# A change to a kernel

A Trainium2 kernel in raw Bass. Each change is traced through the code before it is run; then its result is given, and at the end why.

## The inputs

From the reference program:

~~~python
kernel_name = 'mk_gnn_ffn_d2_gnn_r32_921f54'
~~~

The reference program's inputs, by name, type and shape:

~~~text
x: float32 [3125, 256]
src: int32 [50000]
dst: int32 [50000]
edge_type_8: int32 [50000]
node_type_4: int32 [3125]
L0_gnn_W_qkv: float32 [256, 768]
L0_gnn_b_qkv: float32 [768]
L0_gnn_W_out: float32 [256, 256]
L0_gnn_b_out: float32 [256]
L0_ffn_gamma: float32 [256]
L0_ffn_beta: float32 [256]
L0_ffn_Wr: float32 [256, 8]
L0_ffn_br: float32 [8]
L0_ffn_W1: float32 [8, 256, 512]
L0_ffn_b1: float32 [8, 512]
L0_ffn_W2: float32 [8, 512, 256]
L0_ffn_b2: float32 [8, 256]
L1_gnn_k_linears: float32 [4, 256, 256]
L1_gnn_q_linears: float32 [4, 256, 256]
L1_gnn_v_linears: float32 [4, 256, 256]
L1_gnn_a_linears: float32 [4, 256, 256]
L1_gnn_relation_att: float32 [8, 4, 64, 64]
L1_gnn_relation_msg: float32 [8, 4, 64, 64]
L1_gnn_relation_pri: float32 [8, 4]
L1_gnn_skip: float32 [4]
L1_ffn_W_gat: float32 [256, 16]
L1_ffn_att_src: float32 [4, 4]
L1_ffn_att_dst: float32 [4, 4]
L1_ffn_b_gat: float32 [16]
L1_ffn_ln_gamma: float32 [16]
L1_ffn_ln_beta: float32 [16]
L1_ffn_W1: float32 [4, 256, 512]
L1_ffn_b1: float32 [4, 512]
L1_ffn_W2: float32 [4, 512, 256]
L1_ffn_b2: float32 [4, 256]
L1_ffn_edge_index: int32 [2, 32768]
~~~

## The kernel

This version passes the check below. Parts that the changes do not touch are left out, as marked.

~~~python
from contextlib import ExitStack, contextmanager
import numpy as np
import concourse.bass as bass
from concourse import mybir
P = 128
N, D = 3125, 256
NT = 25
NP = NT * P
GROUP = 5
E0 = 50000
ET = 392
ETP = 400
# ... lines 13 to 17 left out
Q = 4
S = U // Q
# ... lines 20 to 22 left out
H = 8
# ... lines 24 to 30 left out
    def __init__(self, eng, sem, start=0, base=None):
        self.eng, self.sem, self.n, self.base = eng, sem, start, base
# ... lines 33 to 45 left out
    def sem(self, name):
        self.nsem += 1
        self.sems.append(self.nc.alloc_semaphore(name=f"{name}_{self.nsem}"))
        return self.sems[-1]
# ... lines 50 to 56 left out
    def sb(self, ctx, name, shape, dt=F32):
        self.nsem += 1
        return ctx.enter_context(self.nc.sbuf_tensor(f"{name}_{self.nsem}", shape, dt))
# ... lines 60 to 64 left out
def bc(ap, shape):
    return ap.to_broadcast(list(shape))
# ... lines 67 to 71 left out
    k.ident = k.sb(ctx, "ident", [P, P])
# ... lines 73 to 78 left out
    k.mean = k.sb(ctx, "mean", [P, NT])
    k.rstd = k.sb(ctx, "rstd", [P, NT])
# ... lines 81 to 106 left out
    k.ntype = k.sb(ctx, "ntype", [P, NP])
# ... lines 108 to 131 left out
        pt = [k.ps(c, f"pt{i}") for i in range(4)]
        s_load, s_gload, s_const, s_v, s_cnt, s_rec, s_recd = [k.sem(x) for x in
            ("loaded", "gate_loaded", "const_done", "dve", "counts_summed", "rec_ready", "rec_stored")]
        s_step, s_got, s_tr, s_loc, s_locd = [k.sem(x) for x in ("steps_ready", "got", "turned", "loc_ready", "loc_stored")]
# ... lines 136 to 272 left out
def tile_of(t3, t, n=1):
    return t3[:, bass.ds(t, n), :].rearrange("p a b -> p (a b)")
def held(j):
    return 0 if j == 0 else 1
# ... lines 277 to 281 left out
        xn = k.sb(c, "xn", [P, GROUP, D])
        xt = k.sb(c, "xt", [P, GROUP, 2, P])
        stage = k.sb(c, "stage", [P, GROUP, 2 * D])
        pt = [k.ps(c, f"pt{i}") for i in range(2)]
        pa = [k.ps(c, f"pa{i}") for i in range(2)]
        pb = [k.ps(c, f"pb{i}") for i in range(2)]
        s_w, s_xn, s_tr, s_xt, s_mm, s_out = [k.sem(x) for x in
            ("w_loaded", "xn_ready", "turned", "xt_ready", "qkv_ready", "staged")]
# ... lines 290 to 307 left out
                def norm(i, j, first):
                    t = i * GROUP + j
                    if not first:
                        e.wait_ge(s_tr, t - GROUP + 1)
                    e.tensor_scalar(xn[:, j, :], tile_of(k.x, t), k.mean[:, bass.ds(t, 1)],
                                    k.rstd[:, bass.ds(t, 1)], ALU.subtract, ALU.mult).then_inc(s_xn, 1)
# ... lines 314 to 322 left out
                def turn(i, first):
                    for j in range(GROUP):
                        norm(i, j, first)
                    for j in range(GROUP):
                        emit(i, j, first)
# ... lines 328 to 332 left out
                def turn(i, first):
                    for j in range(GROUP):
                        t = i * GROUP + j
                        a.wait_ge(s_tr, t + 1)
                        if not first:
                            a.wait_ge(s_mm, t - GROUP + 1)
                        a.activation(xt[:, j, :, :], pt[j % 2][:, 0:256].rearrange("p (c n) -> p c n", c=2),
                                     ACT.Copy).then_inc(s_xt, 1)
# ... lines 341 to 346 left out
                def turn(i, first):
                    for j in range(GROUP):
                        t = i * GROUP + j
                        pe.wait_ge(s_xn, t + 1)
                        if not first or j >= 2:
                            pe.wait_ge(s_xt, t - held(j))
                        for c_ in range(2):
                            ins = pe.transpose(pt[j % 2][:, c_ * P:(c_ + 1) * P], xn[:, j, c_ * P:(c_ + 1) * P],
                                               k.ident[:, :])
                        ins.then_inc(s_tr, 1)
                    for j in range(GROUP):
                        t = i * GROUP + j
                        pe.wait_ge(s_xt, t + 1)
                        if not first or j >= 2:
                            pe.wait_ge(s_out, t - held(j))
                        for half, (out, lo, hi) in enumerate(((pb[j % 2][:, 0:256], 0, 256), (pa[j % 2][:, :], 256, 768))):
                            for c_ in range(2):
                                ins = pe.matmul(out, xt[:, j, c_, :], w[:, c_, lo:hi], start=(c_ == 0), stop=(c_ == 1))
                        ins.then_inc(s_mm, 1)
# ... lines 366 to 385 left out
        pq = [k.ps(c, f"pq{i}", [P, Q * D]) for i in range(2)]
        s_first, s_idx, s_hot, s_q, s_prod, s_part, s_add, s_let = [k.sem(x) for x in
            ("score_first", "idx_ready", "hot_ready", "q_picked", "product", "part_ready", "added", "fetch_let")]
# ... lines 389 to 458 left out
                def turn(i, first):
                    tiles = load(i * U)
                    for j in range(S):
                        n = i * S + j
                        pick(n, j, i)
                        if not first or j >= 1:
                            multiply(n - 1, (j - 1) % S, i + (1 if j else 0))
                        if not first or j >= 2:
                            add(n - 2, j % 2, tiles[j * Q:j * Q + Q])
                        if not first or j >= 1:
                            reduce(n - 1, (j - 1) % S)
# ... lines 470 to 480 left out
def softmax_numerators(k, score, ex, scale, vv, idx, v_d, v_idx, v_rows):
    nc, io = k.nc, k.io
    L = CG * P
    with ExitStack() as c:
# ... lines 485 to 498 left out
        pt = [k.ps(c, f"pt{i}") for i in range(7)]
# ... lines 500 to 503 left out
        s_dif, s_ex, s_exd, s_got, s_b, s_bk = [k.sem(x) for x in
# ... lines 505 to 610 left out
def edge_messages(k, ex, acc, vv, idx, v_d, v_idx, v_rows, heads):
# ... lines 612 to 614 left out
    with ExitStack() as c:
# ... lines 616 to 619 left out
        s_gap, s_first, s_idx, s_msg, s_exc, s_pick, s_mm, s_acc, s_let = [k.sem(x) for x in
            ("gap_ready", "msg_first", "idx_ready", "msg_ready", "ex_ready", "pick_ready", "summed", "added", "fetch_let")]
        s_g = [k.sem(f"rows_in{b}") for b in range(S)]
        with k.block() as block:
# ... lines 624 to 634 left out
            def _(a):
                with a.Fori(0, TURNS) as i:
                    for j in range(S):
                        n, b = i * S + j, j % 2
                        a.wait_ge(s_pick, n + 1)
                        for r in range(Q):
                            ins = a.activation(gap[:, b, r, :], k.iota[:, :], ACT.Abs,
                                               bias=k.step_neg[:, bass.ds(n * Q + r, 1)])
# ... lines 643 to 648 left out
            def _(e):
# ... lines 650 to 654 left out
                def make(n, j, i, first):
                    b = j % 2
                    e.wait_ge(s_mm, n + 1)
# ... lines 658 to 665 left out
                def next_indices(n, j):
                    e.wait_ge(s_msg, n + 1)
                    e.tensor_copy(idx[:, j, :], v_idx[:, bass.ds(n * Q + S * Q, Q)]).then_inc(s_idx, 1)
                def adds(n, b, node):
                    e.wait_ge(s_mm, n + 3)
                    for r in range(Q):
                        e.wait_ge(s_acc, n * Q + r + 1)
                        to = acc[:, bass.ds(node[r], 1), :].rearrange("p a w -> p (a w)")
                        e.tensor_tensor(to, to, pm[b * Q + r][:, 0:W], ALU.add).then_inc(s_acc, 1)
                def turn(i, first):
                    node = load(i * U + (LAG - Q))
                    for j in range(S):
                        n = i * S + j
                        make(n, j, i, first)
                        if not first or j:
                            adds(n - 1, (j - 1) % 2, node[j * Q:j * Q + Q])
                        next_indices(n, j)
                load = registers(k, e, k.step_block, NT - 1, "node")
                turn(0, True)
                with e.Fori(1, TURNS) as i:
# ... lines 686 to 690 left out
            def _(pe):
                def turn(i, first):
                    for j in range(S):
                        n, b = i * S + j, j % 2
                        pe.wait_ge(s_pick, n + 3)
                        pe.wait_ge(s_exc, n + 1)
                        pe.wait_ge(s_msg, n + 1)
                        if not first or j >= 2:
                            pe.wait_ge(s_acc, n * Q - (Q - 1))
                        for r in range(Q):
                            ins = pe.matmul(pm[b * Q + r][:, 0:W], pick[:, b, r, :], msg[:, b, r, :], start=True,
                                            stop=True)
                        ins.then_inc(s_mm, 1)
                turn(0, True)
                with pe.Fori(1, TURNS) as i:
                    turn(i, False)
def reciprocal_sums(k, e, s_v, acc, rden):
    done = Chain(e, s_v)
    done(e.tensor_scalar(rden[:, :, :], acc[:, :, D:], 1e-30, None, ALU.max))
    done(e.reciprocal(rden[:, :, :], rden[:, :, :]))
def finish0(k, acc):
    nc, io = k.nc, k.io
    with ExitStack() as c:
        w = k.sb(c, "wout", [P, 2, D])
        b = k.sb(c, "bout", [P, D])
        rden = k.sb(c, "rden", [P, NT, H])
        hn = k.sb(c, "hn", [P, GROUP, D])
        xn = k.sb(c, "xn", [P, GROUP, D])
        xt = k.sb(c, "xt", [P, GROUP, 2, P])
        pt = [k.ps(c, f"pt{i}") for i in range(2)]
        py = [k.ps(c, f"py{i}") for i in range(2)]
        neg = k.sb(c, "neg", [P, NP // 4], BF)
        s_neg, s_cleared = k.sem("neg_ready"), k.sem("mask_cleared")
        s_w, s_v, s_a, s_b, s_hn, s_tr, s_xt, s_mm, s_y, s_x = [k.sem(x) for x in
            ("w_loaded", "dve", "normed", "scaled", "h_ready", "turned", "xt_ready", "product", "biased", "x_ready")]
        with k.block() as block:
            @block.sync
            def _(sp):
# ... lines 729 to 732 left out
                for t in range(NT):
                    sp.dma_start(clear[t], bc(neg[:, :].unsqueeze(1), (P, 4, NP // 4))).then_inc(s_cleared, 16)
                sp.wait_ge(s_cleared, 16 * NT)
            @block.vector
            def _(e):
# ... lines 738 to 766 stand in the diff
                def turn(i, first):
                    for j in range(GROUP):
                        t = i * GROUP + j
                        a.wait_ge(s_tr, t + 1)
                        if not first:
                            a.wait_ge(s_mm, t - GROUP + 1)
                        a.activation(xt[:, j, :, :], pt[j % 2][:, 0:256].rearrange("p (c n) -> p c n", c=2),
                                     ACT.Copy).then_inc(s_xt, 1)
                turn(0, True)
                with a.Fori(1, NT // GROUP) as i:
                    turn(i, False)
# ... lines 778 to 804 stand in the diff
    with k.block() as block:
        @block.vector
        def _(e):
            with e.Fori(0, NT // GROUP) as i:
                for j in range(GROUP):
                    t = i * GROUP + j
                    e.tensor_scalar(tile_of(out, t), tile_of(x, t), k.mean[:, bass.ds(t, 1)],
                                    k.rstd[:, bass.ds(t, 1)], ALU.subtract, ALU.mult).then_inc(s_v, 1)
            e.wait_ge(s_v, NT)
def columns(k, x, xnt, router, w_router, R, affine):
    nc, io = k.nc, k.io
    with ExitStack() as c:
        wr = k.sb(c, "wr", [P, 2, R])
        gb = k.sb(c, "gb", [P, 2, 2])
        xn = k.sb(c, "xn", [P, GROUP, D])
# ... lines 820 to 827 stand in the diff
            def _(sp):
                sp.dma_start(wr[:, :, :], io[w_router].rearrange("(c p) n -> p c n", p=P)).then_inc(s_w, 16)
                if affine:
                    for n, name in enumerate(affine):
# ... lines 832 to 852 stand in the diff
                def turn(i, first):
                    for j in range(GROUP):
                        t = i * GROUP + j
                        a.wait_ge(s_tr, t + 1)
                        if not first:
# ... lines 858 to 869 stand in the diff
                    turn(i, False)
# ... lines 871 to 888 stand in the diff
                        for h in range(2):
# ... lines 890 to 898 stand in the diff
        b = k.sb(c, "b", [P, E])
        work = k.sb(c, "work", [P, NT, E])
# ... lines 901 to 905 left out
        s_b, s_v, s_d, s_e = [k.sem(x) for x in ("b_loaded", "dve", "gap_ready", "exp_ready")]
        wide = lambda a: bc(a[:, :].unsqueeze(2), (P, NT, E))
        iota = bc(k.iota[:, 0:E].unsqueeze(1), (P, NT, E))
        with k.block() as block:
            if b_router:
                @block.sync
                def _(sp):
                    sp.dma_start(b[:, :], row_bc(io[b_router], P)).then_inc(s_b, 16)
            @block.vector
            def _(e):
                done = Chain(e, s_v)
                if b_router:
                    e.wait_ge(s_b, 16)
                    done(e.tensor_tensor(score[:, :, :], score[:, :, :], bc(b[:, :].unsqueeze(1), (P, NT, E)), ALU.add))
                done(e.tensor_copy(work[:, :, :], score[:, :, :]))
                for n in range(2):
# ... lines 922 to 925 left out
                    done(e.tensor_tensor(one[n][:, :, :], cand[:, :, :], wide(pick), ALU.is_equal))
# ... lines 927 to 929 left out
                done(e.tensor_tensor(m[1][:, :], m[1][:, :], m[0][:, :], ALU.subtract))
# ... lines 931 to 942 left out
def mark_mask(k, block, c):
# ... lines 944 to 947 left out
    def _(g):
# ... lines 949 to 958 left out
        with g.Fori(0, GT // 2 - 1) as i:
            for b in range(2):
                g.wait_ge(s_mark, i * 32 + 16 * b + 16)
                scatter(1 - b)
                g.tensor_copy(idx[:, b:b + 1], k.mask_pos[:, bass.ds(i * 2 + b + 2, 1)]).then_inc(s_i, 1)
# ... lines 964 to 967 left out
def experts(k, xnt, gate, E):
# ... lines 969 to 972 left out
    with ExitStack() as c:
# ... lines 974 to 980 left out
        py = [k.ps(c, f"py{i}") for i in range(2)]
        s_w, s_h, s_g, s_y, s_b, s_x = [k.sem(x) for x in
            ("w_loaded", "hidden", "gelu_ready", "product", "biased", "x_ready")]
        with k.block() as block:
# ... lines 985 to 993 left out
            def _(pe):
                pe.wait_ge(s_w, 64)
                def hidden(i, n, first):
                    if not first:
                        pe.wait_ge(s_g, i * E + n - 1)
                    for f in range(FC):
                        for h in range(2):
                            ins = pe.matmul(ph[n % 2][:, f * P:(f + 1) * P], w1[:, n, h, f * P:(f + 1) * P],
                                            xnt[:, h, bass.ds(i * P, P)], start=(h == 0), stop=(h == 1))
                    ins.then_inc(s_h, 1)
                def output(i, n, first):
                    pe.wait_ge(s_g, i * E + n + 1)
                    if not first:
                        pe.wait_ge(s_b, i * E + n - 1)
# ... lines 1008 to 1011 left out
                def turn(i, first):
                    hidden(i, 0, first)
                    for n in range(E):
                        if n + 1 < E:
                            hidden(i, n + 1, first and n + 1 < 2)
                        output(i, n, first and n < 2)
                turn(0, True)
                with pe.Fori(1, NT) as i:
                    turn(i, False)
            @block.scalar
            def _(a):
                a.wait_ge(s_w, 64)
                def turn(i, first):
                    for n in range(E):
                        a.wait_ge(s_h, i * E + n + 1)
                        if not (first and n < 2):
                            a.wait_ge(s_y, i * E + n - 1)
                        for f in range(FC):
                            ins = a.activation(ht[:, n % 2, f, :], ph[n % 2][:, f * P:(f + 1) * P], ACT.Gelu,
                                               bias=b1s[:, n, f:f + 1])
                        ins.then_inc(s_g, 1)
                turn(0, True)
                with a.Fori(1, NT) as i:
                    turn(i, False)
            @block.vector
            def _(e):
                e.wait_ge(s_w, 64)
                e.sem_inc(s_x, 1)
                with e.Fori(0, NT) as i:
                    for n in range(E):
                        e.wait_ge(s_y, i * E + n + 1)
                        e.tensor_tensor(y[:, n % 2, :], py[n % 2][:, 0:D], b2s[:, n, :], ALU.add).then_inc(s_b, 1)
                        e.wait_ge(s_b, i * E + n + 1)
                        e.wait_ge(s_x, i * E + n + 1)
                        e.scalar_tensor_tensor(tile_of(k.x, i), y[:, n % 2, :],
                                               tile_of(gate, i)[:, n:n + 1], tile_of(k.x, i),
                                               ALU.mult, ALU.add).then_inc(s_x, 1)
                e.wait_ge(s_x, NT * E + 1)
def project1(k, qres):
    nc, io = k.nc, k.io
    T, R = 4, 8
    with ExitStack() as c:
        w = k.sb(c, "wkvq", [P, 3, T, 2, D])
# ... lines 1055 to 1061 stand in the diff
        pk = k.ps(c, "pk")
        pq = k.ps(c, "pq")
        po = [k.ps(c, f"po{i}") for i in range(4)]
        s_w, s_blk, s_v, s_xn, s_tr, s_xm, s_kv, s_q, s_kvt, s_qs = [k.sem(x) for x in
            ("w_loaded", "rel_loaded", "dve", "xn_ready", "turned", "masked", "kv_ready", "q_ready",
             "kvt_ready", "q_kept")]
        s_o, s_od, s_oa, s_rel = [k.sem(x) for x in ("out_ready", "out_kept_dve", "out_kept_act", "rel_scaled")]
        s_st = [k.sem(f"stored{j}") for j in range(2)]
        kv_to = [x.rearrange("(t p r) d -> p t (r d)", p=P, r=R) for x in (k.kr_d, k.vr_d)]
        with k.block() as block:
            @block.sync
            def _(sp):
                for n, name in enumerate(("k_linears", "v_linears", "q_linears")):
                    sp.dma_start(w[:, n, :, :, :], io[name].rearrange("t (c p) o -> p t c o", p=P)).then_inc(s_w, 16)
                sp.dma_start(pri[:, :, :].rearrange("p r h -> p (r h)"), row_bc(io["pri"], P)).then_inc(s_w, 16)
                for n, name in enumerate(("att_t", "msg")):
# ... lines 1078 to 1080 left out
                def turn(i, first):
                    for j in range(GROUP):
                        t = i * GROUP + j
                        sp.wait_ge(s_od, (t + 1) * 4)
                        sp.wait_ge(s_oa, (t + 1) * 4)
                        for n in range(2):
                            sp.dma_start(kv_to[n][:, bass.ds(t, 1), :].rearrange("p a f -> p (a f)"),
                                         stage[:, j % 2, n, :, :].rearrange("p r d -> p (r d)")
                                         ).then_inc(s_st[j % 2], 16)
                with sp.Fori(0, NT // GROUP) as i:
# ... lines 1091 to 1093 left out
            def free_stage(eng, i, j, first):
                uses = (3, 2)[j % 2]
                if not first or j >= 2:
# ... lines 1097 to 1103 stand in the diff
            @block.vector
            def _(e):
                done = Chain(e, s_v)
                e.wait_ge(s_w, 64)
                e.wait_ge(s_blk, 16 * 8)
                done(e.tensor_scalar(pri[:, :, :], pri[:, :, :], 0.125, None, ALU.mult))
                for h in range(4):
                    o = (h % 2) * 64
# ... lines 1112 to 1142 stand in the diff
                    for j in range(GROUP):
                        t = i * GROUP + j
                        free_stage(a, i, j, first)
                        a.wait_ge(s_kv, t + 1)
                        a.activation(kvt[:, j % 2, :, :], pk[:, :].rearrange("p (m n) -> p m n", m=4),
                                     ACT.Copy).then_inc(s_kvt, 1)
                        a.wait_ge(s_q, t + 1)
                        a.activation(tile_of(qres, t), pq[:, 0:D], ACT.Copy).then_inc(s_qs, 1)
                        for m in range(1, 8, 2):
                            a.wait_ge(s_o, t * 8 + m + 1)
                            a.activation(stage_head(j, m), po[m % 4][:, :].rearrange("p (r d) -> p r d", r=R),
                                         ACT.Copy).then_inc(s_oa, 1)
                turn(0, True)
                with a.Fori(1, NT // GROUP) as i:
                    turn(i, False)
            @block.tensor
# ... lines 1159 to 1166 stand in the diff
                    for h in range(2):
# ... lines 1168 to 1179 stand in the diff
                            pe.wait_ge(s_qs, t)
                        for m in range(4):
                            for n in range(T):
# ... lines 1183 to 1210 stand in the diff
    with ExitStack() as c:
        w = k.sb(c, "wa", [P, T, 2, D])
        skip = k.sb(c, "skip", [P, T])
        rden = k.sb(c, "rden", [P, NT, H])
        hn = k.sb(c, "hn", [P, GROUP, D])
        xm = k.sb(c, "xm", [P, GROUP, T, 2, P])
        pt = [k.ps(c, f"pt{i}") for i in range(2)]
        py = [k.ps(c, f"py{i}") for i in range(2)]
        s_w, s_v, s_sig, s_wr, s_hn, s_tr, s_xm, s_mm, s_x = [k.sem(x) for x in
            ("w_loaded", "dve", "sigmoid", "w_ready", "h_ready", "turned", "masked", "product", "x_ready")]
        with k.block() as block:
# ... lines 1222 to 1230 left out
            def _(e):
                done = Chain(e, s_v)
                reciprocal_sums(k, e, k.sem("sums"), acc, rden)
                e.wait_ge(s_w, 32)
                e.wait_ge(s_sig, 1)
# ... lines 1236 to 1283 stand in the diff
                        for n in range(T):
                            for h in range(2):
# ... lines 1286 to 1294 stand in the diff
    nc, io = k.nc, k.io
    E, F = 4, 512
    FC = F // P
    B = 8
    with ExitStack() as c:
# ... lines 1300 to 1303 left out
        mask = k.sb(c, "mask", [P, 2, NP], BF)
# ... lines 1305 to 1314 left out
        pt = [k.ps(c, f"pt{i}") for i in range(4)]
        ph = [k.ps(c, f"ph{i}") for i in range(2)]
        py = [k.ps(c, f"py{i}") for i in range(2)]
        s_w, s_v, s_t, s_tk, s_row, s_all, s_mx, s_cp = [k.sem(x) for x in
            ("w_loaded", "dve", "turned", "row_kept", "row_ready", "row_spread", "maxima", "maxima_kept")]
# ... lines 1320 to 1334 left out
        with k.block() as block:
            @block.sync
            def _(sp):
# ... lines 1338 to 1341 left out
                for j in range(2):
                    sp.dma_start(mask[:, j, :], rows[:, j, :]).then_inc(s_m[j], 16)
# ... lines 1344 to 1362 left out
            def _(g):
# ... lines 1364 to 1366 left out
                def fetch(n, b, i):
                    g.wait_ge(s_rk, n + 1)
                    g.tensor_copy(idx[:, b, :], k.gpair[:, bass.ds(n * B, B), 1]).then_inc(s_idx, 1)
# ... lines 1370 to 1375 left out
                def keep(n, b, turns):
                    g.wait_ge(s_rows[b], turns * (16 * B))
                    g.tensor_copy(rs_all[:, bass.ds(n * B, B), :], rs[:, b, :, :]).then_inc(s_rk, 1)
# ... lines 1379 to 1431 left out
            def _(a):
# ... lines 1433 to 1442 left out
                def gelu(m, b, n):
                    a.wait_ge(s_h, m + 1)
                    a.wait_ge(s_y, m + 1)
                    for f in range(FC):
                        ins = a.activation(ht[:, b, f, :], ph[b][:, f * P:(f + 1) * P], ACT.Gelu,
                                           bias=b1s[:, n, f:f + 1])
                    ins.then_inc(s_g, 1)
                def keep(m, b, uses, n, t):
                    a.wait_ge(s_y, m + 3)
                    a.wait_ge(s_st[b], uses * 16 + 16)
                    a.activation(y[:, b, :], py[b][:, 0:D], ACT.Copy).then_inc(s_yk, 1)
                    a.wait_ge(s_yk, m + 3)
                    a.dma_start(y_to[n][:, bass.ds(t, 1), :].rearrange("p a d -> p (a d)"), y[:, b, :]
                                ).then_inc(s_st[b], 16)
# ... lines 1457 to 1503 left out
def gate_sums(k, gs, gd, rs_all, yall, score):
# ... lines 1505 to 1507 left out
    with ExitStack() as c:
# ... lines 1509 to 1525 left out
        s_w, s_first, s_idx, s_v, s_e, s_ex, s_hot, s_mm, s_own, s_ownx, s_var, s_std = [k.sem(x) for x in
# ... lines 1527 to 1673 left out
    s_x, s_o = [k.sem(f"x_ready{g}") for g in range(NT // GROUP)], k.sem("stored")
    s_scaled = k.sem("scaled")
# ... lines 1676 to 1743 left out
    heads, rows, scale = ((8, NP, 32 ** -0.5), (4, NP * 8, 1.0))[layer]
# ... lines 1745 to 1748 left out
        acc = k.sb(c, "acc", [P, NT, D + H])
# ... lines 1750 to 1764 left out
        xnt = k.sb(c, "xnt", [P, 2, NP])
# ... lines 1766 to 1768 left out
                xn = k.sb(c3, "xn", [P, NT, D])
# ... lines 1770 to 1783 left out
            xnt = k.sb(c2, "xnt", [P, 2, NP])
# ... lines 1785 to 1805 left out
    last = NP - 1
# ... lines 1807 to 1818 left out
        "ntype": pad(node_type_4, NP, 0), "gsrc_t": tiles(g[0], 16), "gdst_t": tiles(g[1], 16),
# ... lines 1820 to 1845 left out
~~~

## The check

Each version is built for the chip and then run in the instruction-level simulator with its race detector on. The run must end, and the outputs must be finite and agree with the reference within bounds. A version can fail by a data race, a semaphore race, a deadlock, NaN or inf, wrong values, a read of memory that it has not written, or a refusal by the build. The simulator fills memory that was never written with NaN and refuses most reads of bytes that still belong to an earlier tile.

## Change 1, to the kernel above

~~~diff
--- before.py
+++ after.py
@@ -738,29 +738,34 @@
                 e.memset(neg[:, :], -BIG).then_inc(s_neg, 1)
                 e.wait_ge(s_w, 32)
                 reciprocal_sums(k, e, s_v, acc, rden)
-                def turn(i, first):
+                def scaled(t, j, first):
+                    if not first:
+                        e.wait_ge(s_tr, t - GROUP + 1)
+                        e.wait_ge(s_x, t - GROUP + 1)
+                    e.tensor_scalar(xn[:, j, :], tile_of(k.x, t), k.mean[:, bass.ds(t, 1)],
+                                    k.rstd[:, bass.ds(t, 1)], ALU.subtract, ALU.mult).then_inc(s_a, 1)
+                    e.tensor_tensor(hn[:, j, :].rearrange("p (d h) -> p h d", h=H),
+                                    tile_of(acc, t)[:, 0:D].rearrange("p (h d) -> p h d", h=H),
+                                    bc(tile_of(rden, t).unsqueeze(2), (P, H, D // H)), ALU.mult).then_inc(s_b, 1)
+                    e.wait_ge(s_a, t + 1)
+                    e.wait_ge(s_b, t + 1)
+                    e.tensor_tensor(hn[:, j, :], hn[:, j, :], xn[:, j, :], ALU.add).then_inc(s_hn, 1)
+                def turn(i, first, last):
                     for j in range(GROUP):
                         t = i * GROUP + j
-                        if not first:
-                            e.wait_ge(s_tr, t - GROUP + 1)
-                        e.tensor_scalar(xn[:, j, :], tile_of(k.x, t), k.mean[:, bass.ds(t, 1)],
-                                        k.rstd[:, bass.ds(t, 1)], ALU.subtract, ALU.mult).then_inc(s_a, 1)
-                        e.tensor_tensor(hn[:, j, :].rearrange("p (d h) -> p h d", h=H),
-                                        tile_of(acc, t)[:, 0:D].rearrange("p (h d) -> p h d", h=H),
-                                        bc(tile_of(rden, t).unsqueeze(2), (P, H, D // H)), ALU.mult).then_inc(s_b, 1)
-                        e.wait_ge(s_a, t + 1)
-                        e.wait_ge(s_b, t + 1)
-                        e.tensor_tensor(hn[:, j, :], hn[:, j, :], xn[:, j, :], ALU.add).then_inc(s_hn, 1)
-                    for j in range(GROUP):
-                        t = i * GROUP + j
+                        if not last or j + 3 < GROUP:
+                            scaled(t + 3, (j + 3) % GROUP, first and j + 3 < GROUP)
                         e.wait_ge(s_mm, t + 1)
+                        e.wait_ge(s_hn, t + 1)
                         e.tensor_tensor(xn[:, j, :], py[j % 2][:, 0:D], b[:, :], ALU.add).then_inc(s_y, 1)
                         e.wait_ge(s_y, t + 1)
                         e.tensor_tensor(tile_of(k.x, t), tile_of(k.x, t), xn[:, j, :], ALU.add).then_inc(s_x, 1)
-                turn(0, True)
-                with e.Fori(1, NT // GROUP) as i:
-                    e.wait_ge(s_x, i * GROUP)
-                    turn(i, False)
+                for j in range(3):
+                    scaled(j, j, True)
+                turn(0, True, False)
+                with e.Fori(1, NT // GROUP - 1) as i:
+                    turn(i, False, False)
+                turn(NT // GROUP - 1, False, True)
                 e.wait_ge(s_x, NT)
             @block.scalar
             def _(a):
@@ -778,27 +783,30 @@
             @block.tensor
             def _(pe):
                 pe.wait_ge(s_w, 32)
-                def turn(i, first):
+                def turned(t, j, first):
+                    pe.wait_ge(s_hn, t + 1)
+                    if not first or j >= 2:
+                        pe.wait_ge(s_xt, t - held(j))
+                    for h in range(2):
+                        ins = pe.transpose(pt[j % 2][:, h * P:(h + 1) * P], hn[:, j, h * P:(h + 1) * P],
+                                           k.ident[:, :])
+                    ins.then_inc(s_tr, 1)
+                def turn(i, first, last):
                     for j in range(GROUP):
                         t = i * GROUP + j
-                        pe.wait_ge(s_hn, t + 1)
-                        if not first or j >= 2:
-                            pe.wait_ge(s_xt, t - held(j))
-                        for h in range(2):
-                            ins = pe.transpose(pt[j % 2][:, h * P:(h + 1) * P], hn[:, j, h * P:(h + 1) * P],
-                                               k.ident[:, :])
-                        ins.then_inc(s_tr, 1)
-                    for j in range(GROUP):
-                        t = i * GROUP + j
+                        if not last or j + 1 < GROUP:
+                            turned(t + 1, (j + 1) % GROUP, first and j + 1 < GROUP)
                         pe.wait_ge(s_xt, t + 1)
                         if not first or j >= 2:
                             pe.wait_ge(s_y, t - held(j))
                         for h in range(2):
                             ins = pe.matmul(py[j % 2][:, 0:D], xt[:, j, h, :], w[:, h, :], start=(h == 0), stop=(h == 1))
                         ins.then_inc(s_mm, 1)
-                turn(0, True)
-                with pe.Fori(1, NT // GROUP) as i:
-                    turn(i, False)
+                turned(0, 0, True)
+                turn(0, True, False)
+                with pe.Fori(1, NT // GROUP - 1) as i:
+                    turn(i, False, False)
+                turn(NT // GROUP - 1, False, True)
 def normalize(k, x, out):
     nc = k.nc
     s_v = k.sem("normed")
@@ -820,8 +828,8 @@
         xt = k.sb(c, "xt", [P, GROUP, 2, P])
         pt = [k.ps(c, f"pt{i}") for i in range(2)]
         pr = [k.ps(c, f"pr{i}") for i in range(2)]
-        s_w, s_xn, s_tr, s_xt, s_mm, s_r, s_cp = [k.sem(x) for x in
-            ("w_loaded", "xn_ready", "turned", "xt_ready", "routed", "router_kept", "xt_kept")]
+        s_w, s_xn, s_tr, s_xt, s_mm, s_r, s_xk = [k.sem(x) for x in
+            ("w_loaded", "xn_ready", "turned", "xt_ready", "routed", "router_kept", "xnt_kept")]
         n_w = 1 + 2 * bool(affine)
         with k.block() as block:
             @block.sync
@@ -832,21 +840,40 @@
                         sp.dma_start(gb[:, n, :], io[name].rearrange("p c -> p c")).then_inc(s_w, 16)
             @block.vector
             def _(e):
-                def turn(i, first):
+                def norm(t, j, first):
+                    if not first:
+                        e.wait_ge(s_tr, t - GROUP + 1)
+                    e.tensor_scalar(xn[:, j, :], tile_of(x, t), k.mean[:, bass.ds(t, 1)],
+                                    k.rstd[:, bass.ds(t, 1)], ALU.subtract, ALU.mult).then_inc(s_xn, 1)
+                def keep(t, j):
+                    e.wait_ge(s_tr, t + 1)
+                    to, src = xnt[:, :, bass.ds(t * P, P)], pt[j % 2][:, 0:2 * P].rearrange("p (c n) -> p c n", c=2)
+                    if affine:
+                        for h in range(2):
+                            ins = e.tensor_scalar(to[:, h, :], src[:, h, :], gb[:, 0, h:h + 1], gb[:, 1, h:h + 1],
+                                                  ALU.mult, ALU.add)
+                        ins.then_inc(s_xk, 1)
+                    else:
+                        e.tensor_copy(to, src).then_inc(s_xk, 1)
+                def turn(i, first, last):
                     for j in range(GROUP):
                         t = i * GROUP + j
-                        if not first:
-                            e.wait_ge(s_tr, t - GROUP + 1)
-                        e.tensor_scalar(xn[:, j, :], tile_of(x, t), k.mean[:, bass.ds(t, 1)],
-                                        k.rstd[:, bass.ds(t, 1)], ALU.subtract, ALU.mult).then_inc(s_xn, 1)
-                    for j in range(GROUP):
-                        t = i * GROUP + j
+                        if not last or j + 1 < GROUP:
+                            keep(t + 1, (j + 1) % GROUP)
+                        if not last or j + 3 < GROUP:
+                            norm(t + 3, (j + 3) % GROUP, first and j + 3 < GROUP)
                         e.wait_ge(s_mm, t + 1)
                         e.tensor_copy(tile_of(router, t), pr[j % 2][:, 0:R]).then_inc(s_r, 1)
-                turn(0, True)
-                with e.Fori(1, NT // GROUP) as i:
-                    turn(i, False)
+                e.wait_ge(s_w, 16 * n_w)
+                for j in range(3):
+                    norm(j, j, True)
+                keep(0, 0)
+                turn(0, True, False)
+                with e.Fori(1, NT // GROUP - 1) as i:
+                    turn(i, False, False)
+                turn(NT // GROUP - 1, False, True)
                 e.wait_ge(s_r, NT)
+                e.wait_ge(s_xk, NT)
             @block.scalar
             def _(a):
                 a.wait_ge(s_w, 16 * n_w)
@@ -858,12 +885,11 @@
                             a.wait_ge(s_mm, t - GROUP + 1)
                         for h in range(2):
                             src = pt[j % 2][:, h * P:(h + 1) * P]
-                            for n, to in enumerate((xt[:, j, h, :], xnt[:, h, bass.ds(t * P, P)])):
-                                if affine:
-                                    ins = a.activation(to, src, ACT.Identity, bias=gb[:, 1, h:h + 1],
-                                                       scale=gb[:, 0, h:h + 1])
-                                else:
-                                    ins = a.activation(to, src, ACT.Copy)
+                            if affine:
+                                ins = a.activation(xt[:, j, h, :], src, ACT.Identity, bias=gb[:, 1, h:h + 1],
+                                                   scale=gb[:, 0, h:h + 1])
+                            else:
+                                ins = a.activation(xt[:, j, h, :], src, ACT.Copy)
                         ins.then_inc(s_xt, 1)
                 turn(0, True)
                 with a.Fori(1, NT // GROUP) as i:
@@ -871,18 +897,20 @@
             @block.tensor
             def _(pe):
                 pe.wait_ge(s_w, 16 * n_w)
-                def turn(i, first):
+                def turned(t, j, first):
+                    pe.wait_ge(s_xn, t + 1)
+                    if not first or j >= 2:
+                        for kept in (s_xt, s_xk):
+                            pe.wait_ge(kept, t - held(j))
+                    for h in range(2):
+                        ins = pe.transpose(pt[j % 2][:, h * P:(h + 1) * P], xn[:, j, h * P:(h + 1) * P],
+                                           k.ident[:, :])
+                    ins.then_inc(s_tr, 1)
+                def turn(i, first, last):
                     for j in range(GROUP):
                         t = i * GROUP + j
-                        pe.wait_ge(s_xn, t + 1)
-                        if not first or j >= 2:
-                            pe.wait_ge(s_xt, t - held(j))
-                        for h in range(2):
-                            ins = pe.transpose(pt[j % 2][:, h * P:(h + 1) * P], xn[:, j, h * P:(h + 1) * P],
-                                               k.ident[:, :])
-                        ins.then_inc(s_tr, 1)
-                    for j in range(GROUP):
-                        t = i * GROUP + j
+                        if not last or j + 1 < GROUP:
+                            turned(t + 1, (j + 1) % GROUP, first and j + 1 < GROUP)
                         pe.wait_ge(s_xt, t + 1)
                         if not first or j >= 2:
                             pe.wait_ge(s_r, t - held(j))
@@ -890,9 +918,11 @@
                             ins = pe.matmul(pr[j % 2][:, 0:R], xt[:, j, h, :], wr[:, h, :], start=(h == 0),
                                             stop=(h == 1))
                         ins.then_inc(s_mm, 1)
-                turn(0, True)
-                with pe.Fori(1, NT // GROUP) as i:
-                    turn(i, False)
+                turned(0, 0, True)
+                turn(0, True, False)
+                with pe.Fori(1, NT // GROUP - 1) as i:
+                    turn(i, False, False)
+                turn(NT // GROUP - 1, False, True)
 def top2_gates(k, score, gate, E, b_router=None):
     nc, io = k.nc, k.io
     with ExitStack() as c:
@@ -1055,7 +1085,7 @@
         rel = k.sb(c, "rel", [P, 2, 2, R, 64])
         pri = k.sb(c, "pri", [P, R, 4])
         xn = k.sb(c, "xn", [P, GROUP, D])
-        xm = k.sb(c, "xm", [P, 2, T, 2, P])
+        xm = k.sb(c, "xm", [P, GROUP, T, 2, P])
         kvt = k.sb(c, "kvt", [P, 2, 4, P])
         stage = k.sb(c, "stage", [P, 2, 2, R, D])
         pt = [k.ps(c, f"pt{i}") for i in range(2)]
@@ -1097,7 +1127,7 @@
                     eng.wait_ge(s_st[j % 2], i * (32 * uses) + 32 * (j // 2))
             def mask(e, j, t, n):
                 return e.scalar_tensor_tensor(
-                    xm[:, j % 2, n, :, :], bc(k.ntype[:, bass.ds(t * P, P)].unsqueeze(1), (P, 2, P)), float(n),
+                    xm[:, j, n, :, :], bc(k.ntype[:, bass.ds(t * P, P)].unsqueeze(1), (P, 2, P)), float(n),
                     pt[j % 2][:, 0:2 * P].rearrange("p (c n) -> p c n", c=2), ALU.is_equal, ALU.mult)
             def stage_head(j, m):
                 return stage[:, j % 2, m // 4, :, (m % 4) * 64:(m % 4 + 1) * 64]
@@ -1112,31 +1142,36 @@
                     blk = rel[o:o + 64, 0, h // 2, :, :]
                     done(e.tensor_tensor(blk, blk, bc(pri[o:o + 64, :, h:h + 1], (64, R, 64)), ALU.mult))
                 e.sem_inc(s_rel, 1)
-                def norm(i, j, first):
-                    t = i * GROUP + j
+                def norm(t, j, first):
                     if not first:
                         e.wait_ge(s_tr, t - GROUP + 1)
                     e.tensor_scalar(xn[:, j, :], tile_of(k.x, t), k.mean[:, bass.ds(t, 1)],
                                     k.rstd[:, bass.ds(t, 1)], ALU.subtract, ALU.mult).then_inc(s_xn, 1)
-                def turn(i, first):
-                    for j in range(GROUP):
-                        norm(i, j, first)
+                def masks(t, j, first):
+                    e.wait_ge(s_tr, t + 1)
+                    if not first:
+                        e.wait_ge(s_q, t - GROUP + 1)
+                    for n in range(T):
+                        mask(e, j, t, n).then_inc(s_xm, 1)
+                def turn(i, first, last):
                     for j in range(GROUP):
                         t = i * GROUP + j
-                        e.wait_ge(s_tr, t + 1)
-                        if not first or j >= 2:
-                            e.wait_ge(s_q, t - held(j))
-                        for n in range(T):
-                            ins = mask(e, j, t, n)
-                            ins.then_inc(s_xm, 1)
+                        if not last or j + 1 < GROUP:
+                            masks(t + 1, (j + 1) % GROUP, first and j + 1 < GROUP)
+                        if not last or j + 3 < GROUP:
+                            norm(t + 3, (j + 3) % GROUP, first and j + 3 < GROUP)
                         free_stage(e, i, j, first)
                         for m in range(0, 8, 2):
                             e.wait_ge(s_o, t * 8 + m + 1)
                             e.tensor_copy(stage_head(j, m), po[m % 4][:, :].rearrange("p (r d) -> p r d", r=R)
                                           ).then_inc(s_od, 1)
-                turn(0, True)
-                with e.Fori(1, NT // GROUP) as i:
-                    turn(i, False)
+                for j in range(3):
+                    norm(j, j, True)
+                masks(0, 0, True)
+                turn(0, True, False)
+                with e.Fori(1, NT // GROUP - 1) as i:
+                    turn(i, False, False)
+                turn(NT // GROUP - 1, False, True)
             @block.scalar
             def _(a):
                 def turn(i, first):
@@ -1159,8 +1194,7 @@
             def _(pe):
                 pe.wait_ge(s_w, 64)
                 pe.wait_ge(s_rel, 1)
-                def turned(i, j, first):
-                    t = i * GROUP + j
+                def turned(t, j, first):
                     pe.wait_ge(s_xn, t + 1)
                     if not first or j >= 2:
                         pe.wait_ge(s_xm, (t - held(j)) * T)
@@ -1168,12 +1202,11 @@
                         ins = pe.transpose(pt[j % 2][:, h * P:(h + 1) * P], xn[:, j, h * P:(h + 1) * P],
                                            k.ident[:, :])
                     ins.then_inc(s_tr, 1)
-                def turn(i, first):
-                    turned(i, 0, first)
+                def turn(i, first, last):
                     for j in range(GROUP):
                         t = i * GROUP + j
-                        if j + 1 < GROUP:
-                            turned(i, j + 1, first)
+                        if not last or j + 1 < GROUP:
+                            turned(t + 1, (j + 1) % GROUP, first and j + 1 < GROUP)
                         pe.wait_ge(s_xm, (t + 1) * T)
                         if not first or j:
                             pe.wait_ge(s_kvt, t)
@@ -1183,28 +1216,28 @@
                                 for h in range(2):
                                     ins = pe.matmul(pk[:, m * P:(m + 1) * P],
                                                     w[:, m // 2, n, h, (m % 2) * P:(m % 2 + 1) * P],
-                                                    xm[:, j % 2, n, h, :], start=(n == 0 and h == 0),
+                                                    xm[:, j, n, h, :], start=(n == 0 and h == 0),
                                                     stop=(n == T - 1 and h == 1))
                         ins.then_inc(s_kv, 1)
                         for n in range(T):
                             for h in range(2):
-                                ins = pe.matmul(pq[:, 0:D], xm[:, j % 2, n, h, :], w[:, 2, n, h, :],
+                                ins = pe.matmul(pq[:, 0:D], xm[:, j, n, h, :], w[:, 2, n, h, :],
                                                 start=(n == 0 and h == 0), stop=(n == T - 1 and h == 1))
                         ins.then_inc(s_q, 1)
                         pe.wait_ge(s_kvt, t + 1)
                         for m in range(8):
-                            mine = s_od if m % 2 == 0 else s_oa
-                            if m >= 4:
-                                pe.wait_ge(mine, t * 4 + m // 2 - 1)
-                            elif not first or j:
-                                pe.wait_ge(mine, t * 4 - 1 + m // 2)
+                            if m % 2 == 0 and (m >= 4 or not first or j):
+                                for kept in (s_od, s_oa):
+                                    pe.wait_ge(kept, t * 4 - 1 + m // 2)
                             mine = slice((m % 2) * 64, (m % 2 + 1) * 64)
                             pe.matmul(po[m % 4][:, :], kvt[mine, j % 2, m // 2, :],
                                       rel[mine, m // 4, m // 2 % 2, :, :].rearrange("p r d -> p (r d)"),
                                       start=True, stop=True).then_inc(s_o, 1)
-                turn(0, True)
-                with pe.Fori(1, NT // GROUP) as i:
-                    turn(i, False)
+                turned(0, 0, True)
+                turn(0, True, False)
+                with pe.Fori(1, NT // GROUP - 1) as i:
+                    turn(i, False, False)
+                turn(NT // GROUP - 1, False, True)
 def finish1(k, acc):
     nc, io = k.nc, k.io
     T = 4
@@ -1236,48 +1269,55 @@
                 for n in range(T):
                     done(e.tensor_scalar(w[:, n, :, :], w[:, n, :, :], skip[:, n:n + 1], None, ALU.mult))
                 e.sem_inc(s_wr, 1)
-                def turn(i, first):
+                def scaled(t, j, first):
+                    if not first:
+                        e.wait_ge(s_tr, t - GROUP + 1)
+                    e.tensor_tensor(hn[:, j, :].rearrange("p (h d) -> p h d", h=4),
+                                    tile_of(acc, t)[:, 0:D].rearrange("p (h d) -> p h d", h=4),
+                                    bc(tile_of(rden, t)[:, 0:4].unsqueeze(2), (P, 4, D // 4)),
+                                    ALU.mult).then_inc(s_hn, 1)
+                def masks(t, j, first):
+                    e.wait_ge(s_tr, t + 1)
+                    if not first:
+                        e.wait_ge(s_mm, t - GROUP + 1)
+                    for n in range(T):
+                        e.scalar_tensor_tensor(
+                            xm[:, j, n, :, :], bc(k.ntype[:, bass.ds(t * P, P)].unsqueeze(1), (P, 2, P)), float(n),
+                            pt[j % 2][:, 0:2 * P].rearrange("p (c n) -> p c n", c=2), ALU.is_equal,
+                            ALU.mult).then_inc(s_xm, 1)
+                def turn(i, first, last):
                     for j in range(GROUP):
                         t = i * GROUP + j
-                        if not first:
-                            e.wait_ge(s_tr, t - GROUP + 1)
-                        e.tensor_tensor(hn[:, j, :].rearrange("p (h d) -> p h d", h=4),
-                                        tile_of(acc, t)[:, 0:D].rearrange("p (h d) -> p h d", h=4),
-                                        bc(tile_of(rden, t)[:, 0:4].unsqueeze(2), (P, 4, D // 4)),
-                                        ALU.mult).then_inc(s_hn, 1)
-                    for j in range(GROUP):
-                        t = i * GROUP + j
-                        e.wait_ge(s_tr, t + 1)
-                        if not first:
-                            e.wait_ge(s_mm, t - GROUP + 1)
-                        for n in range(T):
-                            e.scalar_tensor_tensor(
-                                xm[:, j, n, :, :], bc(k.ntype[:, bass.ds(t * P, P)].unsqueeze(1), (P, 2, P)), float(n),
-                                pt[j % 2][:, 0:2 * P].rearrange("p (c n) -> p c n", c=2), ALU.is_equal,
-                                ALU.mult).then_inc(s_xm, 1)
-                    for j in range(GROUP):
-                        t = i * GROUP + j
+                        if not last or j + 1 < GROUP:
+                            masks(t + 1, (j + 1) % GROUP, first and j + 1 < GROUP)
+                        if not last or j + 3 < GROUP:
+                            scaled(t + 3, (j + 3) % GROUP, first and j + 3 < GROUP)
                         e.wait_ge(s_mm, t + 1)
                         e.tensor_tensor(tile_of(k.x, t), tile_of(k.x, t), py[j % 2][:, 0:D], ALU.add).then_inc(s_x, 1)
-                turn(0, True)
-                with e.Fori(1, NT // GROUP) as i:
-                    turn(i, False)
+                for j in range(3):
+                    scaled(j, j, True)
+                masks(0, 0, True)
+                turn(0, True, False)
+                with e.Fori(1, NT // GROUP - 1) as i:
+                    turn(i, False, False)
+                turn(NT // GROUP - 1, False, True)
                 e.wait_ge(s_x, NT)
             @block.tensor
             def _(pe):
                 pe.wait_ge(s_wr, 1)
-                def turn(i, first):
+                def turned(t, j, first):
+                    pe.wait_ge(s_hn, t + 1)
+                    if not first or j >= 2:
+                        pe.wait_ge(s_xm, (t - held(j)) * T)
+                    for h in range(2):
+                        ins = pe.transpose(pt[j % 2][:, h * P:(h + 1) * P], hn[:, j, h * P:(h + 1) * P],
+                                           k.ident[:, :])
+                    ins.then_inc(s_tr, 1)
+                def turn(i, first, last):
                     for j in range(GROUP):
                         t = i * GROUP + j
-                        pe.wait_ge(s_hn, t + 1)
-                        if not first or j >= 2:
-                            pe.wait_ge(s_xm, (t - held(j)) * T)
-                        for h in range(2):
-                            ins = pe.transpose(pt[j % 2][:, h * P:(h + 1) * P], hn[:, j, h * P:(h + 1) * P],
-                                               k.ident[:, :])
-                        ins.then_inc(s_tr, 1)
-                    for j in range(GROUP):
-                        t = i * GROUP + j
+                        if not last or j + 1 < GROUP:
+                            turned(t + 1, (j + 1) % GROUP, first and j + 1 < GROUP)
                         pe.wait_ge(s_xm, (t + 1) * T)
                         if not first or j >= 2:
                             pe.wait_ge(s_x, t - held(j))
@@ -1286,9 +1326,11 @@
                                 ins = pe.matmul(py[j % 2][:, 0:D], xm[:, j, n, h, :], w[:, n, h, :],
                                                 start=(n == 0 and h == 0), stop=(n == T - 1 and h == 1))
                         ins.then_inc(s_mm, 1)
-                turn(0, True)
-                with pe.Fori(1, NT // GROUP) as i:
-                    turn(i, False)
+                turned(0, 0, True)
+                turn(0, True, False)
+                with pe.Fori(1, NT // GROUP - 1) as i:
+                    turn(i, False, False)
+                turn(NT // GROUP - 1, False, True)
 def leaky(e, done, out, x):
     done(e.scalar_tensor_tensor(out, x, 0.2, x, ALU.mult, ALU.max))
 def gate_tables(k, h16, gs, gd, rs_all, xnt):
~~~

### Trace

1. The hunks in order.
- `finish0` vector: `scaled` runs three tiles ahead. It adds waits on `s_x` (t-4) and `s_hn` (t+1) and drops the loop-head `s_x` wait. It touches `xn`, `hn`, `py`, `k.x`.
- `finish0` tensor: `turned` runs one tile ahead and touches `pt`, `s_hn`, `s_xt`, `s_tr`.
- `columns`: `s_cp` becomes `s_xk`.
- `columns` vector: the new `keep` reads PSUM `pt[j % 2]` and writes `xnt`. `norm` runs three ahead, and a wait on `s_w` is new.
- `columns` scalar: writes only `xt`.
- `columns` tensor: `turned` runs one ahead and waits on `s_xt` and `s_xk`.
- `project1`: `xm` grows from 2 to 5 slots. `masks` runs one ahead, `norm` three ahead, and the `po` waits are merged.
- `finish1`: the same pipelining for `scaled`, `masks`, `turned`.

2. `finish0` vector. Is slot reuse of `xn` and `hn` ordered?
- Prologue: `scaled(0..2)`. Step t=0 runs `scaled(3)`, t=1 runs `scaled(4)`, both with `first` true.
- Step t=2 runs `scaled(5, 0, False)`, which waits `s_tr>=1` and `s_x>=1`. These cover the transpose of tile 0 reading `hn[:,0]` and the last add of tile 0 reading `xn[:,0]`. Both slots are free.
- The `xn[:, j, :]` write from `py` follows `e.wait_ge(s_hn, t + 1)`, so the read of `xn` in `scaled(t)` is complete.
- The `k.x` tile t write follows its read in `scaled(t)` through the `s_a` wait.
- Middle: t=12 runs `scaled(15, 0)`, waiting `s_tr>=11` and `s_x>=11`. Both are given by tile 10.
- Last turn: t=20 and t=21 run tiles 23 and 24, then the calls stop. `s_hn` totals 25.

3. `finish0` tensor. Is the `pt` bank free, and can the engines lock?
- Tile 5 has j=0, bank 0, also used by tile 4. `held(0)` is 0, so it waits `s_xt>=5`, the copy of tile 4.
- Tile 6 has j=1, bank 1, last used by tile 3. It waits `s_xt>=5`, which is more than enough. Tile 7 (bank 0, tile 5) waits `s_xt>=6`.
- Progress: PE step t needs `s_hn>=t+2`, given at vector step t-2 or in the prologue. It also needs `s_y>=t-held(j)`, from vector step t-1 at the latest, which needs only `s_mm>=t`. The scalar copy of tile t needs `s_tr>=t+1` and `s_mm>=t-4`. No cycle forms.

4. `columns`, the new reader of `pt`. Who reads the bank after the transpose of tile t?
- Writer: `pe.transpose(pt[j % 2][:, h * P:(h + 1) * P], ...)`, then `ins.then_inc(s_tr, 1)`.
- Scalar reader: `a.wait_ge(s_tr, t + 1)`, then `src = pt[j % 2][:, h * P:(h + 1) * P]` in two activations.
- Vector reader: `e.wait_ge(s_tr, t + 1)`, then `src = pt[j % 2][:, 0:2 * P]`.
- Both cover all 128 partitions of the same tile. Columns 0 to 255 in fp32 are 1 KiB, inside one 2 KiB bank.
- Tile 0: the vector stream is `s_w`, `norm(0..2)`, then `keep(0, 0)`, which blocks on `s_tr>=1`. The scalar stream is `s_w`, then the wait `s_tr>=1`, with `first` true and so no `s_mm` wait. One increment releases both engines onto `pt[0]`.
- Does any wait order the two? The vector engine waits only on `s_w`, `s_tr`, `s_mm`, `s_r`, `s_xk`. It never waits on `s_xt`. The scalar engine waits on `s_w`, `s_tr`, `s_mm`, never on `s_xk`.
- Indirectly, `keep(t+1)` stands before `e.wait_ge(s_mm, t + 1)`. The latest `s_mm` value seen is t, which implies the scalar copy only up to tile t-1. The scalar wait `s_mm>=t-4` implies `keep` only for earlier tiles.
- The Trainium skill, page "PSUM — Partial Sum Buffer", states that two engines on one bank and quadrant at once raise a collision error, a ScalarE read against a VectorE read included, and that colliding readers mostly get wrong data.
- Before the change only the scalar engine read `pt` here. The change creates an unordered ScalarE and VectorE pair on one bank for each of the 25 tiles, starting at tile 0.

5. `columns`, the rest.
- Writer against readers: tile 5 waits `s_xt>=5` and `s_xk>=5`, tile 2 waits both at 1, so bank reuse is closed.
- Progress: `turned(t+1)` needs `s_xk>=t+1` at most, which is `keep(t)` at vector step t-1. That step needs `s_tr>=t+1`, already issued. `s_xn>=t+2` comes from step t-2.
- Operands: `tensor_scalar` has one PSUM tensor input and two fp32 pointer scalars from `gb`, loaded before `e.wait_ge(s_w, 16 * n_w)`. The two instructions write disjoint halves of `xnt`. `s_xk` totals 25 and meets the final wait.
- The dtype of `xnt` is the default `F32`, the same as `pt` is read.

6. `project1`, masks and `xm`.
- `xm` grows by 3 slots of 4×2×128×4 bytes, 12 KiB per partition. The total cannot be formed, because several tile shapes are left out.
- `masks(5, 0)` waits `s_q>=1`, the last matmul of tile 0 that reads slot 0. The Trainium skill, page "TensorE: Matmul & The Clock Gate", states that matmuls start and end in program order, so the `pk` matmuls are covered too.
- Only the vector engine reads `pt` here. `turned(5)` waits `s_xm>=20`, all masks of tile 4, issued at vector step 3. `masks(t+1)` needs `s_tr>=t+2`, the first work of PE step t, ahead of the `s_o` that the vector engine waits on next.

7. `project1`, the merged `po` waits, t=1.
- m=0 waits both at 3. Bank 0 was last read by the vector copy m=4 of tile 0, the third `s_od` increment. Bank 1 was read by the scalar copy m=5, the third `s_oa` increment.
- m=2 waits 4, which covers copies m=6 and m=7. m=4 waits 5, copies m=0 and m=1 of tile 1. m=6 waits 6.
- `s_oa>=5` needs `s_o>=10`, already issued at m=1. For t=0, m=4 waits 1 and m=6 waits 2. Each odd m is covered by the wait ahead of its even neighbour.

8. `finish1`.
- `scaled(5, 0)` waits `s_tr>=1`, and `masks(5, 0)` waits `s_mm>=1` before it overwrites `xm[:,0]`.
- `turned(5)` waits `s_xm>=20`, given at vector step 3. The matmul of tile 5 waits `s_x>=5` for `py[0]`.
- Only the vector engine reads `pt` and `py`. The counts end at `s_hn` 25, `s_xm` 100, `s_x` 25.

9. Weighing. Steps 2, 3, 6, 7 and 8 close on printed waits, with no deadlock and no miscount. The SBUF growth in step 6 stays unsummed and is a lesser risk. The one open fault is step 4: `keep` and the scalar copy read the same PSUM bank after the same `s_tr` count, with nothing between them on any schedule. It is first met at tile 0 of the first `columns` call. The forecast is a PSUM bank conflict, reported as a data race.

Verdict before the run: it fails with a data race (chance of passing: 20 in 100).

### Result

The version failed with a data race.

~~~text
PsumBankConflict: PSUM bank conflict (core 0): Activation READ(pt0_215) and the earlier DVE READ(pt0_215) both use PSUM bank 0, partitions 0-31, and nothing orders them: the earlier instruction is DVE instruction #2058 and engine Activation is only synchronized with DVE instructions through #2054.
Prior Instruction I-4050 : DVE TensorScalarPtr out=[dt.float32@xnt_204_set+3200:[[6400, 128], [1, 128]]] in=[dt.float32@pt0_215_set+128:[[512, 128], [1, 128]], dt.float32@gb_212_set+1:[[4, 128], [1, 1]], dt.float32@gb_212_set+3:[[4, 128], [1, 1]]] op0=AluOpType.mult reverse0=False op1=AluOpType.add reverse1=False apply_transpose=False is_tensor_scalar_addr=False is_scalar_tensor_tensor=False is_tensor_tensor_scan=False negate_second_output=False  update:S[xnt_kept_225]++1
Current Instruction I-4326 : ACT Activation wait:S[turned_221]>=1 out=[dt.float32@xt_214_set:[[1280, 128], [1, 128]]] in=[dt.float32@pt0_215_set:[[512, 128], [1, 128]], dt.float32@gb_212_set+2:[[4, 128], [1, 1]], dt.float32@gb_212_set:[[4, 128], [1, 1]], 0] func=ActivationFunctionType.Identity 
~~~

## Trying a fix

Step 4 found it. `pt0_215` is `pt[0]` in `columns`; DVE I-4050 is the h=1 `tensor_scalar` of `keep(0, 0)`, and ACT I-4326, waiting only `turned_221>=1`, is the first copy of tile 0. One reader must wait for the other; `keep` can wait on `s_xt`.

~~~diff
--- before.py
+++ after.py
@@ -848,4 +848,5 @@
                 def keep(t, j):
                     e.wait_ge(s_tr, t + 1)
+                    e.wait_ge(s_xt, t + 1)
                     to, src = xnt[:, :, bass.ds(t * P, P)], pt[j % 2][:, 0:2 * P].rearrange("p (c n) -> p c n", c=2)
                     if affine:
~~~

`s_xt>=t+1` puts both scalar reads of a tile before `keep` reads its bank, and the next transpose there waits on `s_xt` and `s_xk`. The new risk is a deadlock: the scalar copy of tile t+1 needs `s_tr>=t+2` and `s_mm>=t-3`, and neither needs `keep(t+1)`, so no cycle forms. The counts stay at 25. A fault hidden in `project1` or `finish1` remains possible, but their waits close on paper. Chance of passing: 88 in 100.

The patched version passed the check.

The run confirms that the `s_xt` wait orders the two readers of `pt` and that the check finds no other fault behind them; the patched version was not run on a chip. The patch cures the fault. It gives up the overlap of the two reads of a tile, and the vector instructions that follow `keep` now stand behind the scalar copy too. The pipelining stays. An `a.wait_ge(s_xk, t + 1)` ahead of the scalar copy would be another place; it was not run. No run tested the hunks alone, so none is proven singly.

## Why change 1 failed

The rule that decides the case comes from the message and from the Trainium skill, page "PSUM — Partial Sum Buffer": two engines may not use one bank and quadrant at once, read against read and disjoint columns included. That page reports error status 1004 and mostly wrong read data, so a chip could report that error and give wrong values when the reads overlap (not run). Before the change the scalar engine was the only reader of `pt` and wrote both `xt` and `xnt`.

The trace in hindsight. Step 4 decided it: it set the two `s_tr` waits side by side and found no wait on `s_xt` or `s_xk` between the two readers. Step 6 left the SBUF total unsummed because shapes were left out; the build accepted the larger `xm`, which settles it. Step 5 took the dtype of `xnt` from the default `F32`; the message prints `dt.float32@xnt_204_set`. The patched version leaves `finish0`, `project1` and `finish1` as changed, which agrees with steps 2, 3, 6, 7 and 8 in the simulator only. It also keeps the waits of the tensor engine on `s_xt` and `s_xk`, in agreement with step 5.

To carry over. When a change moves part of a PSUM evacuation to a second engine, list every engine that reads or writes that bank in the same quadrants, and check that the accesses of any two engines are ordered, directly or through other waits. A shared wait on the producer's semaphore does not order its two waiters.
